# A change to a kernel

A Trainium2 kernel in Tile for eight cores. Each change is traced through the code before it is run; then its result is given, and at the end why.

## The inputs

From the reference program:

~~~python
kernel_name = 'mk_adaln_d2_jaxref_r8_11a483'
~~~

The reference program's inputs, by name, type and shape, before any split over the cores:

~~~text
L0_attn_inputs: bfloat16 [8, 1024, 128]
L0_attn_Wq: bfloat16 [128, 32]
L0_attn_Wk: bfloat16 [128, 32]
L0_attn_Wvdown: bfloat16 [128, 32]
L0_attn_Wvup: bfloat16 [32, 128]
L0_ffn_Wg: bfloat16 [128, 128]
L0_ffn_bg: bfloat16 [128]
L0_ffn_We: bfloat16 [8, 128, 128]
L0_ffn_be: bfloat16 [8, 128]
L0_c: bfloat16 [8, 128]
L0_wmod: bfloat16 [128, 768]
L1_attn_Wq: bfloat16 [128, 128]
L1_attn_Wk: bfloat16 [128, 128]
L1_attn_Wv: bfloat16 [128, 128]
L1_attn_Wout: bfloat16 [128, 128]
L1_attn_bout: bfloat16 [128]
L1_ffn_W1: bfloat16 [8, 512, 128]
L1_ffn_b1: bfloat16 [8, 512]
L1_ffn_W2: bfloat16 [8, 128, 512]
L1_ffn_b2: bfloat16 [8, 128]
L1_c: bfloat16 [8, 128]
L1_wmod: bfloat16 [128, 768]
~~~

## The kernel

This version passes the check below.

~~~python
import numpy as np
import concourse.bass as bass
import concourse.tile as tile
from concourse import mybir
F32 = mybir.dt.float32
BF = mybir.dt.bfloat16
F16 = mybir.dt.float16
U32 = mybir.dt.uint32
ALU = mybir.AluOpType
ACTF = mybir.ActivationFunctionType
AX = mybir.AxisListType
ALL8 = ("core_a", "core_b", "hbm")
NEG = -1e30
EPS = 1e-5
def input_shard_spec():
    return {
        "L0_attn_inputs": (ALL8, None, None),
        "L0_c": (ALL8, None),
        "L1_c": (ALL8, None),
        "L1_ffn_W1": (ALL8, None, None),
        "L1_ffn_b1": (ALL8, None),
        "L1_ffn_W2": (ALL8, None, None),
        "L1_ffn_b2": (ALL8, None),
    }
def _constants():
    ident = np.eye(128, dtype=np.float32)
    cmask = np.where(np.arange(128)[None, :] > np.arange(128)[:, None], NEG, 0.0).astype(np.float32)
    iota8 = np.tile(np.arange(8, dtype=np.float32), (128, 1))
    hm = (np.arange(128)[:, None] // 8 == np.arange(16)[None, :]).astype(np.float32)
    return np.concatenate([ident, cmask, iota8, hm], 1).astype(np.float32)
def kernel(tc, ins, outs):
    nc = tc.nc
    out = outs[0]
    V, S, P, T = nc.vector, nc.scalar, nc.gpsimd, nc.tensor
    consts_np = _constants()
    NC = consts_np.shape[1]
    ctab = nc.inline_tensor(consts_np)
    with (
        tc.sbuf_pool(name="w", bufs=1) as w,
        tc.sbuf_pool(name="big", bufs=1) as big,
        tc.sbuf_pool(name="wk", bufs=4) as wk,
        tc.sbuf_pool(name="pp", bufs=4) as pp,
        tc.psum_pool(name="ps", bufs=1) as ps,
    ):
        mode = {"start": True, "n": 0}
        def mt(dt=F32):
            cols = 512 if dt == F32 else 1024
            if mode["start"]:
                mode["n"] += 1
                if mode["n"] % 4:
                    return ps.tile([128, cols], dt, name="mx", tag="mx", bufs=6, offset=4096)
            return ps.tile([128, cols], dt, name="m", tag="m", bufs=2, offset=0)
        S.preload_act_table_set("natural_log_exp_and_others")
        wz = w.tile([128, 512], BF, name="wz")
        V.memset(wz[:], 0.0)
        def warm(n):
            pz0 = mt()
            for _ in range(n):
                T.matmul(pz0[:], lhsT=wz[:, 0:128], rhs=wz[:], start=True, stop=True)
        warm(11)
        x = big.tile([128, 8, 128], BF, name="x")
        cst = w.tile([128, NC], F32, name="cst")
        csil = w.tile([128, 2], BF, name="csil")
        wm = [w.tile([128, 768], BF, name=f"wm{i}") for i in range(2)]
        xin = ins["L0_attn_inputs"][0].rearrange("(c p) d -> p c d", p=128)
        nc.sync.dma_start(out=x[:, 0:4, :], in_=xin[:, 0:4, :])
        nc.scalar.dma_start(out=wm[0][:], in_=ins["L0_wmod"][:])
        nc.sync.dma_start(out=csil[:, 0:1], in_=ins["L0_c"][:].rearrange("a p -> p a"))
        nc.scalar.dma_start(out=cst[:], in_=ctab[:])
        nc.sync.dma_start(out=x[:, 4:8, :], in_=xin[:, 4:8, :])
        nc.sync.dma_start(out=csil[:, 1:2], in_=ins["L1_c"][:].rearrange("a p -> p a"))
        wq0 = w.tile([128, 96], BF, name="wq0")
        nc.gpsimd.dma_start(out=wq0[:, 0:32], in_=ins["L0_attn_Wq"][:])
        nc.gpsimd.dma_start(out=wq0[:, 32:64], in_=ins["L0_attn_Wk"][:])
        nc.gpsimd.dma_start(out=wq0[:, 64:96], in_=ins["L0_attn_Wvdown"][:])
        wvup = w.tile([32, 128], BF, name="wvup")
        nc.gpsimd.dma_start(out=wvup[:], in_=ins["L0_attn_Wvup"][:])
        wgb = w.tile([128, 128], BF, name="wgb")
        nc.sync.dma_start(out=wgb[:], in_=ins["L0_ffn_Wg"][:])
        we = w.tile([128, 8, 128], BF, name="we")
        nc.sync.dma_start(out=we[:], in_=ins["L0_ffn_We"][:].rearrange("e d f -> d e f"))
        bgp = w.tile([128, 128], BF, name="bgp")
        bep = w.tile([128, 128], BF, name="bep")
        P.memset(bgp[:], 0.0)
        P.memset(bep[:], 0.0)
        nc.gpsimd.dma_start(out=bgp[0:1, :], in_=ins["L0_ffn_bg"][:].rearrange("(a b) -> a b", a=1))
        nc.gpsimd.dma_start(out=bep[0:8, :], in_=ins["L0_ffn_be"][:])
        wl1 = w.tile([128, 4, 128], BF, name="wl1")
        for n, k in enumerate(("Wq", "Wk", "Wv", "Wout")):
            nc.sync.dma_start(out=wl1[:, n, :], in_=ins["L1_attn_" + k][:])
        nc.sync.dma_start(out=wm[1][:], in_=ins["L1_wmod"][:])
        bout = w.tile([128, 128], BF, name="bout")
        nc.sync.dma_start(out=bout[:], in_=ins["L1_attn_bout"][:].rearrange("(a b) -> a b", a=1).to_broadcast([128, 128]))
        b2b = w.tile([128, 128], BF, name="b2b")
        nc.sync.dma_start(out=b2b[:], in_=ins["L1_ffn_b2"][:].to_broadcast([128, 128]))
        w1 = w.tile([128, 4, 128], BF, name="w1")
        nc.sync.dma_start(out=w1[:], in_=ins["L1_ffn_W1"][0].rearrange("(n p) h -> p n h", p=128))
        w2 = w.tile([128, 512], BF, name="w2")
        nc.sync.dma_start(out=w2[:], in_=ins["L1_ffn_W2"][0])
        b1 = w.tile([128, 4], BF, name="b1")
        nc.sync.dma_start(out=b1[:], in_=ins["L1_ffn_b1"][:].rearrange("a (n p) -> p (a n)", p=128))
        identf = cst[:, 0:128]
        cmf = cst[:, 128:256]
        iota8 = cst[:, 256:264]
        hmf = cst[:, 264:280]
        identb = w.tile([128, 128], BF, name="identb")
        V.tensor_copy(identb[:], identf)
        identh = w.tile([128, 128], F16, name="identh")
        V.tensor_copy(identh[:], identf)
        cmb = w.tile([128, 128], BF, name="cmb")
        V.tensor_copy(cmb[:], cmf)
        onesb = w.tile([128, 128], BF, name="onesb")
        V.memset(onesb[:], 1.0)
        e0 = w.tile([128, 128], BF, name="e0")
        V.memset(e0[:], 0.0)
        V.memset(e0[0:1, :], 1.0)
        epst = w.tile([128, 1], F32, name="epst")
        V.memset(epst[:], EPS)
        mhalf = w.tile([128, 1], F32, name="mhalf")
        V.memset(mhalf[:], -0.5)
        m8p = w.tile([128, 4, 128], BF, name="m8p")
        P.memset(m8p[:], 0.0)
        def ln_stats(src, n, tag, act):
            mv = wk.tile([128, n, 2], F32, name="mv" + tag)
            for c in range(n):
                st = wk.tile([128, 6], F32, name="st" + tag)
                V.bn_stats(st[:], src(c))
                V.bn_aggr(mv[:, c, :], st[:])
            rs = wk.tile([128, n], F32, name="rs" + tag)
            if act:
                S.activation(rs[:], mv[:, :, 1], ACTF.Ln, bias=epst[:])
                S.activation(rs[:], rs[:], ACTF.Exp, scale=-0.5)
            else:
                P.tensor_scalar(rs[:], mv[:, :, 1], EPS, 1.0, op0=ALU.add, op1=ALU.mult)
                P.tensor_tensor(rs[:], rs[:], mhalf[:, 0:1].to_broadcast([128, n]), op=ALU.pow)
            return mv, rs
        sil = w.tile([128, 2], F32, name="sil")
        sils = w.tile([128, 2, 2], BF, name="sils")
        colm, gate = [], []
        def silu(l):
            sl = slice(l, l + 1)
            S.activation(sil[:, sl], csil[:, sl], ACTF.Exp, scale=-1.0)
            V.tensor_scalar(sil[:, sl], sil[:, sl], 1.0, None, op0=ALU.add)
            V.reciprocal(sil[:, sl], sil[:, sl])
            V.tensor_tensor(sil[:, sl], sil[:, sl], csil[:, sl], op=ALU.mult)
            V.tensor_copy(sils[:, l, 0:1], sil[:, sl])
            V.tensor_tensor(sils[:, l, 1:2], sil[:, sl], sils[:, l, 0:1], op=ALU.subtract)
        def modulation(l):
            pm = mt()
            for n, k in enumerate((0, 1, 3, 4)):
                for j in range(2):
                    T.matmul(pm[:, n:n + 1], lhsT=wm[l][:, 128 * k:128 * k + 128], rhs=sils[:, l, j:j + 1], start=j == 0, stop=j == 1)
            cm = w.tile([128, 4], F32, name=f"colm{l}")
            V.tensor_copy(cm[:, 0:4:2], pm[:, 0:4:2])
            V.tensor_scalar(cm[:, 1:4:2], pm[:, 1:4:2], 1.0, None, op0=ALU.add)
            colm.append(cm)
            silb = w.tile([128, 2, 128], BF, name=f"silb{l}")
            P.tensor_copy(silb[:], sils[:, l, :].rearrange("p (a b) -> p a b", b=1).to_broadcast([128, 2, 128]))
            pg = mt()
            for n, k in enumerate((2, 5)):
                for j in range(2):
                    T.matmul(pg[:, 128 * n:128 * n + 128], lhsT=silb[:, j, :], rhs=wm[l][:, 128 * k:128 * k + 128], start=j == 0, stop=j == 1)
            g = w.tile([128, 256], F32, name=f"gate{l}")
            sg = wk.tile([128, 256], F32, name="sg")
            V.tensor_scalar(sg[:], pg[:, 0:256], 0.0, 2.0, op0=ALU.is_ge, op1=ALU.mult)
            V.tensor_scalar(sg[:], sg[:], -1.0, None, op0=ALU.add)
            V.tensor_tensor(g[:], pg[:, 0:256], sg[:], op=ALU.mult)
            V.scalar_tensor_tensor(g[:], g[:], 0.25, sg[:], op0=ALU.max, op1=ALU.mult)
            gate.append(g)
        silu(0)
        modulation(0)
        wq3 = w.tile([128, 96], F32, name="wq3")
        wk3 = w.tile([128, 96], F32, name="wk3")
        P.tensor_copy(wq3[:].rearrange("p (r d) -> p r d", r=3), wq0[:, 0:32].rearrange("p (r d) -> p r d", r=1).to_broadcast([128, 3, 32]))
        P.tensor_copy(wk3[:].rearrange("p (r d) -> p r d", r=3), wq0[:, 32:64].rearrange("p (r d) -> p r d", r=1).to_broadcast([128, 3, 32]))
        pw0 = mt(BF)
        T.transpose(pw0[0:32, 0:128], wq0[:, 64:96], identb[:])
        wvdT = w.tile([32, 128], BF, name="wvdT")
        V.tensor_copy(wvdT[:], pw0[0:32, 0:128])
        pwc = mt()
        T.matmul(pwc[:, 0:128], lhsT=wvdT[:], rhs=wvup[:], start=True, stop=True)
        wc = w.tile([128, 128], F32, name="wc")
        V.tensor_tensor(wc[:], pwc[:, 0:128], gate[0][:, 0:128], op=ALU.mult)
        hT = big.tile([128, 1024], F32, name="hT")
        Qst = big.tile([96, 1024], BF, name="Qst")
        Kst = big.tile([96, 1024], BF, name="Kst")
        Vh = big.tile([128, 8, 128], BF, name="Vh")
        Vl = big.tile([128, 8, 128], BF, name="Vl")
        def proj_qk(half):
            sl = slice(512 * half, 512 * half + 512)
            mv, rs = ln_stats(lambda c: x[:, 4 * half + c, :], 4, "a", True)
            pt = mt()
            for cc in range(4):
                c = half * 4 + cc
                xn = wk.tile([128, 128], F32, name="xn")
                V.tensor_scalar(xn[:], x[:, c, :], mv[:, cc, 0:1], rs[:, cc:cc + 1], op0=ALU.subtract, op1=ALU.mult)
                T.transpose(pt[:, 128 * cc:128 * cc + 128], xn[:], identf)
            S.activation(hT[:, sl], pt[:], ACTF.Identity, scale=colm[0][:, 1:2], bias=colm[0][:, 0:1])
            pq = mt()
            T.matmul(pq[0:96, :], lhsT=wq3[:], rhs=hT[:, sl], start=True, stop=True)
            S.copy(Qst[:, sl], pq[0:96, :])
            V.tensor_tensor(Qst[32:64, sl], pq[32:64, :], Qst[32:64, sl], op=ALU.subtract)
            pk = mt()
            T.matmul(pk[0:96, :], lhsT=wk3[:], rhs=hT[:, sl], start=True, stop=True)
            S.copy(Kst[:, sl], pk[0:96, :])
            V.tensor_tensor(Kst[64:96, sl], pk[64:96, :], Kst[64:96, sl], op=ALU.subtract)
        def proj_v(half):
            pv = mt()
            for cc in range(4):
                T.matmul(pv[:, 128 * cc:128 * cc + 128], lhsT=hT[:, 512 * half + 128 * cc:512 * half + 128 * cc + 128], rhs=wc[:], start=True, stop=True)
            vhs = Vh[:, 4 * half:4 * half + 4, :].rearrange("p a b -> p (a b)")
            S.copy(vhs, pv[:])
            V.tensor_tensor(Vl[:, 4 * half:4 * half + 4, :].rearrange("p a b -> p (a b)"), pv[:], vhs, op=ALU.subtract)
        vrb = w.tile([128, 7, 128], F32, name="vrb")
        def v_sums():
            pr = mt()
            for b in range(1, 8):
                T.matmul(pr[:, 0:128], lhsT=onesb[:], rhs=Vh[:, b, :], start=b == 1, stop=b == 7)
            V.tensor_copy(vrb[:, 0, :], pr[:, 0:128])
            cs = w.tile([128, 7, 128], F32, name="cs")
            for a, b in ((1, 4), (4, 7)):
                pr = mt()
                T.matmul(pr[:, 0:128 * (b - a)], lhsT=onesb[:], rhs=Vh[:, a:b, :].rearrange("p a b -> p (a b)"), start=True, stop=True)
                S.copy(cs[:, a:b, :].rearrange("p a b -> p (a b)"), pr[:, 0:128 * (b - a)])
            for i in range(1, 7):
                P.tensor_tensor(vrb[:, i, :], vrb[:, i - 1, :], cs[:, i, :], op=ALU.subtract)
        proj_qk(0)
        wgf = w.tile([128, 128], F32, name="wgf")
        P.tensor_copy(wgf[:], wgb[:])
        hm = w.tile([128, 16, 128], BF, name="hm")
        wT = w.tile([128, 4, 128], BF, name="wT")
        boutg = w.tile([128, 128], F32, name="boutg")
        def l1_weights():
            silu(1)
            modulation(1)
            P.tensor_copy(hm[:], hmf.rearrange("p (a b) -> p a b", b=1).to_broadcast([128, 16, 128]))
            pw = mt(BF)
            for n in range(4):
                T.transpose(pw[:, 128 * n:128 * n + 128], wl1[:, n, :], identb[:])
            V.tensor_copy(wT[:, 0:3, :], pw[:, 0:384].rearrange("p (a b) -> p a b", a=3))
            V.tensor_tensor(wT[:, 3, :], pw[:, 384:512], gate[1][:, 0:128], op=ALU.mult)
            P.tensor_tensor(boutg[:], bout[:], gate[1][:, 0:128], op=ALU.mult)
        def ffn_weights():
            pw2 = mt(BF)
            for n in range(4):
                T.transpose(pw2[:, 128 * n:128 * n + 128], w2[:, 128 * n:128 * n + 128], identb[:])
            w2T = w.tile([128, 512], BF, name="w2T")
            V.tensor_copy(w2T[:], pw2[:, 0:512])
            pf = mt()
            for n in range(4):
                T.matmul(pf[:, 0:128], lhsT=w1[:, n, :], rhs=w2T[:, 128 * n:128 * n + 128], start=n == 0, stop=n == 3)
            wf = w.tile([128, 128], BF, name="wf")
            V.tensor_tensor(wf[:], pf[:, 0:128], gate[1][:, 128:256], op=ALU.mult)
            b1b = w.tile([128, 4, 128], BF, name="b1b")
            P.tensor_copy(b1b[:], b1[:].rearrange("p (a b) -> p a b", b=1).to_broadcast([128, 4, 128]))
            pb = mt()
            for n in range(4):
                T.matmul(pb[:, 0:128], lhsT=b1b[:, n, :], rhs=w2T[:, 128 * n:128 * n + 128], start=n == 0, stop=n == 3)
            bff = w.tile([128, 128], F32, name="bff")
            V.tensor_tensor(bff[:], pb[:, 0:128], b2b[:], op=ALU.add)
            P.tensor_tensor(bff[:], bff[:], gate[1][:, 128:256], op=ALU.mult)
            return wf, bff
        SC = float(32 ** -0.5)
        x2 = big.tile([128, 8, 128], F32, name="x2")
        x2b = big.tile([128, 8, 128], F32, name="x2b")
        QT = big.tile([128, 16, 1024], BF, name="QT")
        KT = big.tile([128, 1024], BF, name="KT")
        V1 = big.tile([128, 8, 16, 9], BF, name="V1")
        P.memset(V1[:], 1.0)
        def l0_chunk(i, early):
            def evac(o_, i_):
                if early:
                    S.copy(o_, i_)
                else:
                    V.tensor_copy(o_, i_)
            def evac_mod(o_, i_, sc, bi):
                if early:
                    S.activation(o_, i_, ACTF.Identity, scale=sc, bias=bi)
                else:
                    V.tensor_scalar(o_, i_, sc, bi, op0=ALU.mult, op1=ALU.add)
            qs = slice(128 * i, 128 * i + 128)
            W = 128 * (i + 1)
            S2 = wk.tile([128, 1024], F32, name="S2", bufs=3)
            m = wk.tile([128, 2], F32, name="mx")
            npc = (W + 511) // 512
            for pc in range(npc):
                w0, w1_ = 512 * pc, min(W, 512 * pc + 512)
                n = w1_ - w0
                pS = mt()
                last = pc == npc - 1
                T.matmul(pS[:, 0:n], lhsT=Qst[:, qs], rhs=Kst[:, w0:w1_], start=True, stop=not last)
                if last:
                    T.matmul(pS[:, n - 128:n], lhsT=identb[:], rhs=cmb[:], start=False, stop=True)
                tz = wk.tile([128, 512], BF, name="tz")
                V.tensor_scalar(tz[:, 0:n], pS[:, 0:n], 0.0, NEG, op0=ALU.is_equal, op1=ALU.mult)
                V.tensor_tensor_reduce(S2[:, w0:w1_], in0=pS[:, 0:n], in1=tz[:, 0:n], scale=1.0,
                                       scalar=(-3e38 if pc == 0 else m[:, 0:1]), op0=ALU.add, op1=ALU.max,
                                       accum_out=m[:, pc:pc + 1])
            yield
            mx = m[:, npc - 1:npc]
            nm = wk.tile([128, 1], F32, name="nm")
            V.tensor_scalar(nm[:], mx, -SC, 0.0, op0=ALU.mult, op1=ALU.add)
            l = wk.tile([128, 1], F32, name="l")
            Pr = wk.tile([128, 1024], F16, name="Pr", bufs=3)
            S.activation(Pr[:, 0:W], S2[:, 0:W], ACTF.Exp, scale=SC, bias=nm[:], accum_out=l[:])
            f = wk.tile([128, 1], F32, name="f")
            P.tensor_scalar(f[:], mx, -1e29, 1.0, op0=ALU.is_lt, op1=ALU.mult)
            if i < 7:
                l2 = wk.tile([128, 1], F32, name="l2")
                P.tensor_scalar(l2[:], f[:], float(1024 - W), l[:], op0=ALU.mult, op1=ALU.add)
                l = l2
            yield
            pt = mt(F16)
            for b in range(i + 1):
                T.transpose(pt[:, 128 * b:128 * b + 128], Pr[:, 128 * b:128 * b + 128], identh[:])
            PT = wk.tile([128, 1024], F16, name="PT", bufs=3)
            evac(PT[:, 0:W], pt[:, 0:W])
            yield
            pa = mt()
            for b in range(i + 1):
                T.matmul(pa[:, 0:128], lhsT=PT[:, 128 * b:128 * b + 128], rhs=Vh[:, b, :], start=b == 0, stop=False)
                T.matmul(pa[:, 0:128], lhsT=PT[:, 128 * b:128 * b + 128], rhs=Vl[:, b, :], start=False, stop=b == i)
            rl = wk.tile([128, 1], F32, name="rl")
            V.reciprocal(rl[:], l[:])
            x1 = wk.tile([128, 128], F32, name="x1")
            if i < 7:
                A = wk.tile([128, 128], F32, name="A")
                V.scalar_tensor_tensor(A[:], vrb[:, i, :], f[:], pa[:, 0:128], op0=ALU.mult, op1=ALU.add)
                V.scalar_tensor_tensor(x1[:], A[:], rl[:], x[:, i, :], op0=ALU.mult, op1=ALU.add)
            else:
                V.scalar_tensor_tensor(x1[:], pa[:, 0:128], rl[:], x[:, i, :], op0=ALU.mult, op1=ALU.add)
            yield
            mv, rs = ln_stats(lambda c: x1[:], 1, "b", early)
            xn = wk.tile([128, 128], F32, name="xn2")
            V.tensor_scalar(xn[:], x1[:], mv[:, 0, 0:1], rs[:], op0=ALU.subtract, op1=ALU.mult)
            pt = mt()
            T.transpose(pt[:, 0:128], xn[:], identf)
            h2 = wk.tile([128, 128], F32, name="h2")
            evac_mod(h2[:], pt[:, 0:128], colm[0][:, 3:4], colm[0][:, 2:3])
            h2b = wk.tile([128, 128], BF, name="h2b")
            P.tensor_copy(h2b[:], h2[:])
            yield
            pl = mt()
            T.matmul(pl[:, 0:128], lhsT=h2[:], rhs=wgf[:], start=True, stop=False)
            T.matmul(pl[:, 0:128], lhsT=e0[:], rhs=bgp[:], start=False, stop=True)
            mx8 = wk.tile([128, 8], F32, name="mx8")
            V.max(mx8[:], pl[:, 0:128])
            ix8 = wk.tile([128, 8], U32, name="ix8")
            V.max_index(ix8[:], mx8[:], pl[:, 0:128])
            ng = wk.tile([128, 1], F32, name="ng")
            V.tensor_scalar(ng[:], mx8[:, 0:1], -1.0, 0.0, op0=ALU.mult, op1=ALU.add)
            je = wk.tile([128, 128], F32, name="je")
            pz = wk.tile([128, 1], F32, name="pz")
            S.activation(je[:], pl[:, 0:128], ACTF.Exp, bias=ng[:], accum_out=pz[:])
            pr_ = wk.tile([128, 1], F32, name="pr_")
            V.reciprocal(pr_[:], pz[:])
            V.tensor_single_scalar(ix8[:, 0:1], ix8[:, 0:1], 7, op=ALU.bitwise_and)
            ixf = wk.tile([128, 1], F32, name="ixf")
            V.tensor_copy(ixf[:], ix8[:, 0:1])
            m8 = wk.tile([128, 8], F32, name="m8")
            V.tensor_scalar(m8[:], iota8, ixf[:], pr_[:], op0=ALU.is_equal, op1=ALU.mult)
            yield
            mp = m8p[:, i % 4, :]
            P.tensor_copy(mp[:, 0:8], m8[:])
            pmt = mt(BF)
            T.transpose(pmt[:, 0:128], mp, identb[:])
            m8T = wk.tile([128, 128], BF, name="m8T")
            evac(m8T[:], pmt[:, 0:128])
            gm = wk.tile([128, 8, 128], BF, name="gm")
            for hf in range(2):
                pg = mt()
                T.matmul(pg[:], lhsT=h2b[:], rhs=we[:, 4 * hf:4 * hf + 4, :].rearrange("p a b -> p (a b)"), start=True, stop=True)
                V.tensor_tensor(gm[:, 4 * hf:4 * hf + 4, :], pg[:].rearrange("p (a b) -> p a b", a=4),
                                m8[:, 4 * hf:4 * hf + 4].rearrange("p (a b) -> p a b", b=1).to_broadcast([128, 4, 128]),
                                op=ALU.mult)
            yield
            py = mt()
            for e in range(8):
                T.matmul(py[:, 0:128], lhsT=identb[:], rhs=gm[:, e, :], start=e == 0, stop=False)
            T.matmul(py[:, 0:128], lhsT=m8T[:], rhs=bep[:], start=False, stop=True)
            yg = wk.tile([128, 128], F32, name="yg")
            V.scalar_tensor_tensor(yg[:], py[:, 0:128], 0.0, gate[0][:, 128:256], op0=ALU.max, op1=ALU.mult)
            V.tensor_tensor(x2[:, i, :], yg[:], x1[:], op=ALU.add)
            P.tensor_tensor(x2b[:, i, :], x2[:, i, :], boutg[:], op=ALU.add)
            yield
            mv, rs = ln_stats(lambda c: x2[:, i, :], 1, "c", early)
            xb = wk.tile([128, 128], BF, name="xb")
            V.tensor_scalar(xb[:], x2[:, i, :], mv[:, 0, 0:1], rs[:], op0=ALU.subtract, op1=ALU.mult)
            ptb = mt(BF)
            T.transpose(ptb[:, 0:128], xb[:], identb[:])
            hb = wk.tile([128, 128], BF, name="hb")
            evac_mod(hb[:], ptb[:, 0:128], colm[1][:, 1:2], colm[1][:, 0:1])
            yield
            pqk = mt()
            T.matmul(pqk[:, 0:128], lhsT=wT[:, 0, :], rhs=hb[:], start=True, stop=True)
            T.matmul(pqk[:, 128:256], lhsT=wT[:, 1, :], rhs=hb[:], start=True, stop=True)
            T.matmul(pqk[:, 256:384], lhsT=hb[:], rhs=wT[:, 2, :], start=True, stop=True)
            qb = wk.tile([128, 128], BF, name="qb")
            evac(qb[:], pqk[:, 0:128])
            evac(KT[:, qs], pqk[:, 128:256])
            evac(V1[:, i, :, 0:8], pqk[:, 256:384].rearrange("p (h d) -> p h d", h=16))
            for eng, h0 in ((V, 0), (P, 10)):
                h1 = 10 if h0 == 0 else 16
                eng.tensor_tensor(QT[:, h0:h1, qs], qb[:].rearrange("p (a b) -> p a b", a=1).to_broadcast([128, h1 - h0, 128]), hm[:, h0:h1, :], op=ALU.mult)
        SC1 = float(8 ** -0.5)
        mine = big.tile([128, 8, 128], BF, name="mine")
        def exps(pS):
            Pt = pp.tile([128, 1024], BF, name="Pt")
            S.activation(Pt[:], pS[:], ACTF.Exp, scale=SC1)
            return Pt
        def tail(i, acc, co, last):
            a3 = acc[:, co:co + 144].rearrange("p (h d) -> p h d", h=16)
            r16 = wk.tile([128, 16], F32, name="r16")
            V.reciprocal(r16[:], a3[:, :, 8])
            an = wk.tile([128, 16, 8], BF, name="an")
            V.tensor_tensor(an[:], a3[:, :, 0:8], r16[:].rearrange("p (a b) -> p a b", b=1).to_broadcast([128, 16, 8]), op=ALU.mult)
            pt = mt(BF)
            T.transpose(pt[:, 0:128], an[:].rearrange("p a b -> p (a b)"), identb[:])
            aT = wk.tile([128, 128], BF, name="aT")
            V.tensor_copy(aT[:], pt[:, 0:128])
            py = mt()
            T.matmul(py[:, 0:128], lhsT=aT[:], rhs=wT[:, 3, :], start=True, stop=True)
            x3 = wk.tile([128, 128], F32, name="x3")
            V.tensor_tensor(x3[:], py[:, 0:128], x2b[:, i, :], op=ALU.add)
            mv, rs = ln_stats(lambda c: x3[:], 1, "d", last)
            x3b = wk.tile([128, 128], F32, name="x3b")
            P.tensor_tensor(x3b[:], x3[:], bff[:], op=ALU.add)
            xb = wk.tile([128, 128], BF, name="xb2")
            V.tensor_scalar(xb[:], x3[:], mv[:, 0, 0:1], rs[:], op0=ALU.subtract, op1=ALU.mult)
            ptb = mt(BF)
            T.transpose(ptb[:, 0:128], xb[:], identb[:])
            hb = wk.tile([128, 128], BF, name="hb2")
            V.tensor_scalar(hb[:], ptb[:, 0:128], colm[1][:, 3:4], colm[1][:, 2:3], op0=ALU.mult, op1=ALU.add)
            pz_ = mt()
            T.matmul(pz_[:, 0:128], lhsT=hb[:], rhs=wf[:], start=True, stop=True)
            V.tensor_tensor(mine[:, i, :], pz_[:, 0:128], x3b[:], op=ALU.add)
        def gather(c0, c1):
            n = c1 - c0
            ev = big.tile([128, 8, n * 128], BF, name=f"every{c0}")
            mh = mine[:, c0:c1, :].rearrange("p a b -> p (a b)")
            with tc.collective(replica_groups=[list(range(8))], shared_outs=[ev[:]], sems=1) as cc:
                (recv,) = cc.sems
                inc = cc.remote_dma_broadcast_einops(ev[:], mh, remote_sem=recv, repeat="R p f -> S p R f")
                cc.wait_inc(recv, inc, acquire=[ev[:]])
            for c in range(n):
                nc.sync.dma_start(out=out[:, 128 * (c0 + c):128 * (c0 + c) + 128, :].rearrange("r p d -> p r d"),
                                  in_=ev[:, :, 128 * c:128 * c + 128])
        accs = {}
        pend = []
        done = {}
        def pv(t):
            qc, kc, h0, Pt = t
            acc, co, first = accs[qc]
            for jj in range(8):
                h = h0 + jj
                st = accs["fresh"].pop(id(acc), False)
                T.matmul(acc[:, co + 9 * h:co + 9 * h + 9], lhsT=Pt[:, 128 * jj:128 * jj + 128], rhs=V1[:, kc, h, :],
                         start=st, stop=done[qc] == 15 and jj == 7, skip_group_check=True)
            done[qc] += 1
            if done[qc] == 16:
                finish_chunk(qc)
        accs["fresh"] = {}
        def finish_chunk(qc):
            tail(qc, accs[qc][0], accs[qc][1], qc == 7)
            if qc in (2, 5):
                gather(qc - 2, qc + 1)
            elif qc > 5:
                gather(qc, qc + 1)
        def open_acc(qcs):
            acc = ps.tile([128, 512], F32, name="acc", tag="acc", bufs=2, offset=12288)
            accs["fresh"][id(acc)] = True
            for n, qc in enumerate(qcs):
                accs[qc] = (acc, 144 * n, n == 0)
                done[qc] = 0
        def unit(u):
            qc, kc, h0 = u
            pS = ps.tile([128, 1024], F32, name="pS", tag="S", bufs=2, offset=4096)
            for jj in range(2):
                T.matmul(pS[:, 512 * jj:512 * jj + 512], lhsT=KT[:, 128 * kc:128 * kc + 128],
                         rhs=QT[:, h0 + 4 * jj:h0 + 4 * jj + 4, 128 * qc:128 * qc + 128], start=True, stop=True)
            Pt = exps(pS)
            pend.append((qc, kc, h0, Pt))
            if len(pend) > 2:
                pv(pend.pop(0))
        queue = []
        def arrive(t):
            if t < 6:
                pairs = [(q, t) for q in range(t)] + [(t, k) for k in range(t + 1)]
            elif t == 7:
                pairs = [(q, k) for q in range(6) for k in (6, 7)]
                pairs += [(q, k) for q in (6, 7) for k in range(8)]
            else:
                pairs = []
            queue.extend((q, k, h0) for q, k in pairs for h0 in (0, 8))
        def drain(n):
            while n and queue:
                u = queue.pop(0)
                if u == (0, 0, 0):
                    open_acc((0, 1, 2))
                if u[0] == 3 and 3 not in accs:
                    open_acc((3, 4, 5))
                if u[0] in (6, 7) and u[0] not in accs:
                    open_acc((u[0],))
                unit(u)
                n -= 1
        gens = {i: l0_chunk(i, i < 3) for i in range(8)}
        NST, D = 10, 3
        for step in range(D * 7 + NST):
            for i in range(8):
                if 0 <= step - D * i < NST:
                    next(gens[i], None)
                    if step - D * i == NST - 1:
                        arrive(i)
            if step == 0:
                proj_qk(1)
            elif step == 1:
                proj_v(0)
                proj_v(1)
                v_sums()
            elif step == 3:
                l1_weights()
            elif step == NST - 1:
                mode["start"] = False
            if step >= NST - 1:
                drain(3)
        wf, bff = ffn_weights()
        drain(10 ** 6)
        while pend:
            pv(pend.pop(0))
~~~

## The check

Each version is built for the chip and then run in the instruction-level simulator with its race detector on. The run must end, and the outputs must be finite and agree with the reference within bounds. A version can fail by a data race, a semaphore race, a deadlock, NaN or inf, wrong values, a read of memory that it has not written, or a refusal by the build. The simulator fills memory that was never written with NaN and refuses most reads of bytes that still belong to an earlier tile. Tile gives a tile its slot at its first write; tiles of one tag take their slots in the order in which the code first writes them, while other ready work may be reordered; a deadlock over slots is found when the kernel is built.

## Change 1, to the kernel above

~~~diff
--- before.py
+++ after.py
@@ -1,3 +1,4 @@
+import heapq
 import numpy as np
 import concourse.bass as bass
 import concourse.tile as tile
@@ -106,9 +107,9 @@
         identb = w.tile([128, 128], BF, name="identb")
         V.tensor_copy(identb[:], identf)
         identh = w.tile([128, 128], F16, name="identh")
-        V.tensor_copy(identh[:], identf)
+        S.copy(identh[:], identf)
         cmb = w.tile([128, 128], BF, name="cmb")
-        V.tensor_copy(cmb[:], cmf)
+        S.copy(cmb[:], cmf)
         onesb = w.tile([128, 128], BF, name="onesb")
         V.memset(onesb[:], 1.0)
         e0 = w.tile([128, 128], BF, name="e0")
@@ -119,7 +120,6 @@
         mhalf = w.tile([128, 1], F32, name="mhalf")
         V.memset(mhalf[:], -0.5)
         m8p = w.tile([128, 4, 128], BF, name="m8p")
-        P.memset(m8p[:], 0.0)
         def ln_stats(src, n, tag, act):
             mv = wk.tile([128, n, 2], F32, name="mv" + tag)
             for c in range(n):
@@ -155,7 +155,7 @@
             V.tensor_scalar(cm[:, 1:4:2], pm[:, 1:4:2], 1.0, None, op0=ALU.add)
             colm.append(cm)
             silb = w.tile([128, 2, 128], BF, name=f"silb{l}")
-            P.tensor_copy(silb[:], sils[:, l, :].rearrange("p (a b) -> p a b", b=1).to_broadcast([128, 2, 128]))
+            V.tensor_copy(silb[:], sils[:, l, :].rearrange("p (a b) -> p a b", b=1).to_broadcast([128, 2, 128]))
             pg = mt()
             for n, k in enumerate((2, 5)):
                 for j in range(2):
@@ -169,8 +169,8 @@
             gate.append(g)
         silu(0)
         modulation(0)
-        wq3 = w.tile([128, 96], F32, name="wq3")
-        wk3 = w.tile([128, 96], F32, name="wk3")
+        wq3 = w.tile([128, 96], BF, name="wq3")
+        wk3 = w.tile([128, 96], BF, name="wk3")
         P.tensor_copy(wq3[:].rearrange("p (r d) -> p r d", r=3), wq0[:, 0:32].rearrange("p (r d) -> p r d", r=1).to_broadcast([128, 3, 32]))
         P.tensor_copy(wk3[:].rearrange("p (r d) -> p r d", r=3), wq0[:, 32:64].rearrange("p (r d) -> p r d", r=1).to_broadcast([128, 3, 32]))
         pw0 = mt(BF)
@@ -186,7 +186,9 @@
         Kst = big.tile([96, 1024], BF, name="Kst")
         Vh = big.tile([128, 8, 128], BF, name="Vh")
         Vl = big.tile([128, 8, 128], BF, name="Vl")
-        def proj_qk(half):
+        hh = big.tile([128, 1024], BF, name="hh")
+        hl = big.tile([128, 1024], BF, name="hl")
+        def norm_t(half):
             sl = slice(512 * half, 512 * half + 512)
             mv, rs = ln_stats(lambda c: x[:, 4 * half + c, :], 4, "a", True)
             pt = mt()
@@ -195,13 +197,19 @@
                 xn = wk.tile([128, 128], F32, name="xn")
                 V.tensor_scalar(xn[:], x[:, c, :], mv[:, cc, 0:1], rs[:, cc:cc + 1], op0=ALU.subtract, op1=ALU.mult)
                 T.transpose(pt[:, 128 * cc:128 * cc + 128], xn[:], identf)
-            S.activation(hT[:, sl], pt[:], ACTF.Identity, scale=colm[0][:, 1:2], bias=colm[0][:, 0:1])
+            S.activation(hh[:, sl], pt[:], ACTF.Identity, scale=colm[0][:, 1:2], bias=colm[0][:, 0:1])
+            V.tensor_scalar(hT[:, sl], pt[:], colm[0][:, 1:2], colm[0][:, 0:1], op0=ALU.mult, op1=ALU.add)
+            V.tensor_tensor(hl[:, sl], hT[:, sl], hh[:, sl], op=ALU.subtract)
+        def proj_qk(half):
+            sl = slice(512 * half, 512 * half + 512)
             pq = mt()
-            T.matmul(pq[0:96, :], lhsT=wq3[:], rhs=hT[:, sl], start=True, stop=True)
+            pk = mt()
+            T.matmul(pq[0:96, :], lhsT=wq3[:], rhs=hh[:, sl], start=True, stop=False)
+            T.matmul(pk[0:96, :], lhsT=wk3[:], rhs=hh[:, sl], start=True, stop=False)
+            T.matmul(pq[0:96, :], lhsT=wq3[:], rhs=hl[:, sl], start=False, stop=True)
+            T.matmul(pk[0:96, :], lhsT=wk3[:], rhs=hl[:, sl], start=False, stop=True)
             S.copy(Qst[:, sl], pq[0:96, :])
             V.tensor_tensor(Qst[32:64, sl], pq[32:64, :], Qst[32:64, sl], op=ALU.subtract)
-            pk = mt()
-            T.matmul(pk[0:96, :], lhsT=wk3[:], rhs=hT[:, sl], start=True, stop=True)
             S.copy(Kst[:, sl], pk[0:96, :])
             V.tensor_tensor(Kst[64:96, sl], pk[64:96, :], Kst[64:96, sl], op=ALU.subtract)
         def proj_v(half):
@@ -224,7 +232,6 @@
                 S.copy(cs[:, a:b, :].rearrange("p a b -> p (a b)"), pr[:, 0:128 * (b - a)])
             for i in range(1, 7):
                 P.tensor_tensor(vrb[:, i, :], vrb[:, i - 1, :], cs[:, i, :], op=ALU.subtract)
-        proj_qk(0)
         wgf = w.tile([128, 128], F32, name="wgf")
         P.tensor_copy(wgf[:], wgb[:])
         hm = w.tile([128, 16, 128], BF, name="hm")
@@ -240,7 +247,7 @@
             V.tensor_copy(wT[:, 0:3, :], pw[:, 0:384].rearrange("p (a b) -> p a b", a=3))
             V.tensor_tensor(wT[:, 3, :], pw[:, 384:512], gate[1][:, 0:128], op=ALU.mult)
             P.tensor_tensor(boutg[:], bout[:], gate[1][:, 0:128], op=ALU.mult)
-        def ffn_weights():
+        def ffn_weights(fw):
             pw2 = mt(BF)
             for n in range(4):
                 T.transpose(pw2[:, 128 * n:128 * n + 128], w2[:, 128 * n:128 * n + 128], identb[:])
@@ -259,14 +266,13 @@
             bff = w.tile([128, 128], F32, name="bff")
             V.tensor_tensor(bff[:], pb[:, 0:128], b2b[:], op=ALU.add)
             P.tensor_tensor(bff[:], bff[:], gate[1][:, 128:256], op=ALU.mult)
-            return wf, bff
+            fw[0], fw[1] = wf, bff
         SC = float(32 ** -0.5)
         x2 = big.tile([128, 8, 128], F32, name="x2")
         x2b = big.tile([128, 8, 128], F32, name="x2b")
         QT = big.tile([128, 16, 1024], BF, name="QT")
         KT = big.tile([128, 1024], BF, name="KT")
         V1 = big.tile([128, 8, 16, 9], BF, name="V1")
-        P.memset(V1[:], 1.0)
         def l0_chunk(i, early):
             def evac(o_, i_):
                 if early:
@@ -296,10 +302,10 @@
                 V.tensor_tensor_reduce(S2[:, w0:w1_], in0=pS[:, 0:n], in1=tz[:, 0:n], scale=1.0,
                                        scalar=(-3e38 if pc == 0 else m[:, 0:1]), op0=ALU.add, op1=ALU.max,
                                        accum_out=m[:, pc:pc + 1])
-            yield
             mx = m[:, npc - 1:npc]
             nm = wk.tile([128, 1], F32, name="nm")
             V.tensor_scalar(nm[:], mx, -SC, 0.0, op0=ALU.mult, op1=ALU.add)
+            yield
             l = wk.tile([128, 1], F32, name="l")
             Pr = wk.tile([128, 1024], F16, name="Pr", bufs=3)
             S.activation(Pr[:, 0:W], S2[:, 0:W], ACTF.Exp, scale=SC, bias=nm[:], accum_out=l[:])
@@ -329,10 +335,10 @@
                 V.scalar_tensor_tensor(x1[:], A[:], rl[:], x[:, i, :], op0=ALU.mult, op1=ALU.add)
             else:
                 V.scalar_tensor_tensor(x1[:], pa[:, 0:128], rl[:], x[:, i, :], op0=ALU.mult, op1=ALU.add)
-            yield
             mv, rs = ln_stats(lambda c: x1[:], 1, "b", early)
             xn = wk.tile([128, 128], F32, name="xn2")
             V.tensor_scalar(xn[:], x1[:], mv[:, 0, 0:1], rs[:], op0=ALU.subtract, op1=ALU.mult)
+            yield
             pt = mt()
             T.transpose(pt[:, 0:128], xn[:], identf)
             h2 = wk.tile([128, 128], F32, name="h2")
@@ -349,6 +355,7 @@
             V.max_index(ix8[:], mx8[:], pl[:, 0:128])
             ng = wk.tile([128, 1], F32, name="ng")
             V.tensor_scalar(ng[:], mx8[:, 0:1], -1.0, 0.0, op0=ALU.mult, op1=ALU.add)
+            yield
             je = wk.tile([128, 128], F32, name="je")
             pz = wk.tile([128, 1], F32, name="pz")
             S.activation(je[:], pl[:, 0:128], ACTF.Exp, bias=ng[:], accum_out=pz[:])
@@ -359,9 +366,9 @@
             V.tensor_copy(ixf[:], ix8[:, 0:1])
             m8 = wk.tile([128, 8], F32, name="m8")
             V.tensor_scalar(m8[:], iota8, ixf[:], pr_[:], op0=ALU.is_equal, op1=ALU.mult)
-            yield
             mp = m8p[:, i % 4, :]
             P.tensor_copy(mp[:, 0:8], m8[:])
+            yield
             pmt = mt(BF)
             T.transpose(pmt[:, 0:128], mp, identb[:])
             m8T = wk.tile([128, 128], BF, name="m8T")
@@ -382,10 +389,10 @@
             V.scalar_tensor_tensor(yg[:], py[:, 0:128], 0.0, gate[0][:, 128:256], op0=ALU.max, op1=ALU.mult)
             V.tensor_tensor(x2[:, i, :], yg[:], x1[:], op=ALU.add)
             P.tensor_tensor(x2b[:, i, :], x2[:, i, :], boutg[:], op=ALU.add)
-            yield
             mv, rs = ln_stats(lambda c: x2[:, i, :], 1, "c", early)
             xb = wk.tile([128, 128], BF, name="xb")
             V.tensor_scalar(xb[:], x2[:, i, :], mv[:, 0, 0:1], rs[:], op0=ALU.subtract, op1=ALU.mult)
+            yield
             ptb = mt(BF)
             T.transpose(ptb[:, 0:128], xb[:], identb[:])
             hb = wk.tile([128, 128], BF, name="hb")
@@ -414,26 +421,34 @@
             V.reciprocal(r16[:], a3[:, :, 8])
             an = wk.tile([128, 16, 8], BF, name="an")
             V.tensor_tensor(an[:], a3[:, :, 0:8], r16[:].rearrange("p (a b) -> p a b", b=1).to_broadcast([128, 16, 8]), op=ALU.mult)
+            yield
             pt = mt(BF)
             T.transpose(pt[:, 0:128], an[:].rearrange("p a b -> p (a b)"), identb[:])
             aT = wk.tile([128, 128], BF, name="aT")
             V.tensor_copy(aT[:], pt[:, 0:128])
+            yield
             py = mt()
             T.matmul(py[:, 0:128], lhsT=aT[:], rhs=wT[:, 3, :], start=True, stop=True)
             x3 = wk.tile([128, 128], F32, name="x3")
             V.tensor_tensor(x3[:], py[:, 0:128], x2b[:, i, :], op=ALU.add)
             mv, rs = ln_stats(lambda c: x3[:], 1, "d", last)
             x3b = wk.tile([128, 128], F32, name="x3b")
-            P.tensor_tensor(x3b[:], x3[:], bff[:], op=ALU.add)
+            P.tensor_tensor(x3b[:], x3[:], fw[1][:], op=ALU.add)
             xb = wk.tile([128, 128], BF, name="xb2")
             V.tensor_scalar(xb[:], x3[:], mv[:, 0, 0:1], rs[:], op0=ALU.subtract, op1=ALU.mult)
+            yield
             ptb = mt(BF)
             T.transpose(ptb[:, 0:128], xb[:], identb[:])
             hb = wk.tile([128, 128], BF, name="hb2")
             V.tensor_scalar(hb[:], ptb[:, 0:128], colm[1][:, 3:4], colm[1][:, 2:3], op0=ALU.mult, op1=ALU.add)
+            yield
             pz_ = mt()
-            T.matmul(pz_[:, 0:128], lhsT=hb[:], rhs=wf[:], start=True, stop=True)
+            T.matmul(pz_[:, 0:128], lhsT=hb[:], rhs=fw[0][:], start=True, stop=True)
             V.tensor_tensor(mine[:, i, :], pz_[:, 0:128], x3b[:], op=ALU.add)
+            if i in (2, 5):
+                gather(i - 2, i + 1)
+            elif i > 5:
+                gather(i, i + 1)
         def gather(c0, c1):
             n = c1 - c0
             ev = big.tile([128, 8, n * 128], BF, name=f"every{c0}")
@@ -461,11 +476,9 @@
                 finish_chunk(qc)
         accs["fresh"] = {}
         def finish_chunk(qc):
-            tail(qc, accs[qc][0], accs[qc][1], qc == 7)
-            if qc in (2, 5):
-                gather(qc - 2, qc + 1)
-            elif qc > 5:
-                gather(qc, qc + 1)
+            g = tail(qc, accs[qc][0], accs[qc][1], qc == 7)
+            for dt in TAIL:
+                at(clock["t"] + dt, lambda: next(g, None))
         def open_acc(qcs):
             acc = ps.tile([128, 512], F32, name="acc", tag="acc", bufs=2, offset=12288)
             accs["fresh"][id(acc)] = True
@@ -482,48 +495,62 @@
             pend.append((qc, kc, h0, Pt))
             if len(pend) > 2:
                 pv(pend.pop(0))
-        queue = []
-        def arrive(t):
-            if t < 6:
-                pairs = [(q, t) for q in range(t)] + [(t, k) for k in range(t + 1)]
-            elif t == 7:
-                pairs = [(q, k) for q in range(6) for k in (6, 7)]
-                pairs += [(q, k) for q in (6, 7) for k in range(8)]
-            else:
-                pairs = []
-            queue.extend((q, k, h0) for q, k in pairs for h0 in (0, 8))
-        def drain(n):
-            while n and queue:
-                u = queue.pop(0)
-                if u == (0, 0, 0):
-                    open_acc((0, 1, 2))
-                if u[0] == 3 and 3 not in accs:
-                    open_acc((3, 4, 5))
-                if u[0] in (6, 7) and u[0] not in accs:
-                    open_acc((u[0],))
-                unit(u)
-                n -= 1
-        gens = {i: l0_chunk(i, i < 3) for i in range(8)}
-        NST, D = 10, 3
-        for step in range(D * 7 + NST):
-            for i in range(8):
-                if 0 <= step - D * i < NST:
-                    next(gens[i], None)
-                    if step - D * i == NST - 1:
-                        arrive(i)
-            if step == 0:
-                proj_qk(1)
-            elif step == 1:
-                proj_v(0)
-                proj_v(1)
-                v_sums()
-            elif step == 3:
-                l1_weights()
-            elif step == NST - 1:
-                mode["start"] = False
-            if step >= NST - 1:
-                drain(3)
-        wf, bff = ffn_weights()
-        drain(10 ** 6)
-        while pend:
-            pv(pend.pop(0))
+        heap = []
+        clock = {"t": 0.0, "seq": 0}
+        TAIL = (0.0, 1.2, 2.4, 5.0, 6.2)
+        EARLY = (0.0, 1.4, 2.2, 3.0, 5.2, 6.2, 7.2, 8.2, 10.0, 12.5, 13.5)
+        LATE = (0.0, 3.8, 5.6, 7.0, 10.6, 11.8, 14.0, 15.8, 18.0, 21.0, 22.2)
+        T0 = 15.5
+        START = (0.0, 2.0, 4.5, 10.0, 22.0, 36.0, 49.0, 61.0)
+        UNIT = 0.95
+        def at(t, fn):
+            clock["seq"] += 1
+            heapq.heappush(heap, (t, clock["seq"], fn))
+        def run():
+            while heap:
+                t, _, fn = heapq.heappop(heap)
+                clock["t"] = t
+                fn()
+        pairs = []
+        for t in range(6):
+            pairs += [(q, t) for q in range(t)] + [(t, k) for k in range(t + 1)]
+        pairs += [(q, k) for q in range(6) for k in (6, 7)]
+        pairs += [(q, k) for q in (6, 7) for k in range(8)]
+        units = [(q, k, h0) for q, k in pairs for h0 in (0, 8)]
+        def issue(u):
+            if u[0] not in accs:
+                open_acc({0: (0, 1, 2), 3: (3, 4, 5)}.get(u[0], (u[0],)))
+            unit(u)
+            if u == units[-1]:
+                while pend:
+                    pv(pend.pop(0))
+        fw = {}
+        norm_t(0)
+        proj_qk(0)
+        P.memset(m8p[:], 0.0)
+        at(0.1, lambda: norm_t(1))
+        at(0.2, lambda: proj_v(0))
+        at(0.3, lambda: proj_v(1))
+        at(0.4, v_sums)
+        at(6.0, l1_weights)
+        at(6.1, lambda: P.memset(V1[:], 1.0))
+        at(9.0, lambda: proj_qk(1))
+        for i in range(8):
+            g = l0_chunk(i, i < 3)
+            for dt in (EARLY if i < 3 else LATE):
+                at(START[i] + dt, lambda g=g: next(g, None))
+        region = []
+        def steady():
+            mode["start"] = False
+            m = tc.manual_schedule(engines={mybir.EngineType.PE, mybir.EngineType.Activation})
+            m.__enter__()
+            region.append(m)
+        at(T0 - 0.01, steady)
+        at(T0 + 10.0, lambda: ffn_weights(fw))
+        ready = [START[i] + (EARLY if i < 3 else LATE)[-1] + 0.05 for i in range(8)]
+        tu = T0
+        for u in units:
+            tu = max(tu + UNIT, ready[u[0]], ready[u[1]])
+            at(tu, lambda u=u: issue(u))
+        run()
+        region[0].__exit__(None, None, None)
~~~

### Trace

1. Hunks in order.
 - `import heapq`.
 - `identh` and `cmb` are now written by `S.copy`; the `m8p` and `V1` memsets move later.
 - `silb` is written on VectorE. `wq3`/`wk3` become bf16.
 - New `hh`, `hl` bf16 [128,1024]; `proj_qk` splits into `norm_t` and `proj_qk`, with `pq` and `pk` open together.
 - `ffn_weights(fw)` fills a dict; `tail` reads `fw[0]`, `fw[1]`.
 - The yields of `l0_chunk` move and one is added; `tail` becomes a generator that ends with `gather`.
 - The step loop becomes a heap of timed callbacks, and a `manual_schedule` region covers PE and Activation from 15.49 on.

2. Constants. `S.copy(cmb[:], cmf)` casts fp32 to bf16 from SBUF to SBUF. −1e30 fits bf16's exponent range, and the 0/1 identity is exact in fp16. ScalarE may read and write SBUF, so both operands are legal. VectorE writing `silb` has one SBUF input at partition 0. Nothing is wrong here.

3. Does the Q/K projection still compute the same thing? `hh` is the bf16 rounding of scale·pt+bias, `hT` holds the fp32 value, and `hl = hT - hh`. The weights `wq0` are bf16 already, so bf16 `wq3` loses nothing. hh+hl keeps about 16 to 17 bits. `Qst` and `Kst` are themselves hi/lo bf16 splits, so the extra error is of their size. `proj_v` still uses the fp32 `hT`. A routing flip at `V.max_index` would need a near tie of that size, which makes it unlikely but not excluded.

4. Are `pq` and `pk` safe as interleaved groups? The order is start pq, start pk, add pq, add pk. Each `mt()` is a full 2 KiB tile, hence its own bank. The Trainium skill's PSUM page says `first_mm` clears only its own bank, over the quadrants written. pk's start therefore leaves pq's bits alone. `pt` is read by both ScalarE and VectorE; Tile serializes accesses by two engines to one bank.

5. Do segment counts match the time lists? `l0_chunk` yields after `nm`, `l`/`l2`, `PT`, `xn2`, `h2b`, `ng`, `mp`, `gm`, `xb` and `hb`: 10 yields, 11 segments. `EARLY` and `LATE` each hold 11 values. `tail` yields after `an`, `aT`, `xb2` and `hb2`: 4 yields, 5 segments, and `TAIL` holds 5. The last `next` runs the `mine` write and `gather`. Closures: `g=g` and `u=u` are bound per trip. In `finish_chunk`, `g` is local to each call, so its lambda sees the right generator.

6. First trips in heap order. Before the heap runs, `norm_t(0)`, `proj_qk(0)` and the `m8p` memset are traced.
 - t=0.0: chunk 0 segment 0 reads `Qst`/`Kst` columns 0:128, which half 0 wrote.
 - 0.1 to 0.4: `norm_t(1)`, `proj_v(0)`, `proj_v(1)`, `v_sums`. After these, `Vh`, `Vl` and `vrb` are first read by chunk 0 segment 3 at 3.0.
 - 6.0: `l1_weights` makes `boutg`, `wT`, `hm`, `gate[1]` and `colm[1]`. Their first readers are chunk 0 at 10.0 (`x2b`), 12.5 and 13.5.
 - 6.1: the `V1` memset, before `evac(V1[...])` at 13.5, so column 8 keeps its ones.
 - 7.2: chunk 0 writes `mp`, after the memset.
 - 9.0: `proj_qk(1)`. Chunk 3 starts at 10.0 and needs only columns 0:512; chunk 4 at 22.0 is the first reader of half 1.
 Every new order puts the writer first.

7. Middle trips. `ffn_weights(fw)` runs at 25.5. The first `tail` needs 16 units of chunk 0, including k=7, whose ready time is 61+22.2+0.05=83.25. So `fw` is filled well before `fw[1][:]` is read. A unit uses chunks q and k at `ready` = last segment + 0.05, so `KT`, `QT` and `V1` are traced before it.

8. Can a slot be demanded before its holder's last access in the code? With PE and Activation in written order, that could be a deadlock.
 - `S2` (bufs=3) lives segment 0 to 1: chunks 0, 1 and 2 hold it 0–1.4, 2–3.4 and 4.5–5.9. The late ones hold it 3.8 each, with starts at least 12 apart.
 - `x1` (bufs=4) lives segment 3 to 8: chunk 0 3.0–10.0, chunk 1 5.0–12.0, chunk 2 7.5–14.5, chunk 3 17.0–28.0. At most three are live.
 - `Pr`, `PT`, `l`, `f` and `m8` span one or two segments each, so fewer.
 - Tails of chunks 0 to 5 are four units apart, 3.8. `x3b` lives from 2.4 to 6.2, also 3.8, so about two at once against four slots.
 - `Pt` has 4 slots and `pend` holds at most 3.
 No tag is oversubscribed.

9. PSUM. From 15.49 `mt()` returns only `m`, banks 0 and 1. `S` has two tiles of two banks, 2 to 5; `acc` takes banks 6 and 7. The first unit is at 16.45. Does any `mx` tile outlive 15.49? Every `mt()` tile is created, filled and read within one segment, so in the code all `mx` accesses precede the first `S` and `acc` writes. No region segment needs more than two live `m` tiles; `gm`'s two `pg` tiles fit.

10. `acc` tiles: (0,1,2), (3,4,5), (6), (7) on two slots. `open_acc((6,))` comes after chunk 2's last unit plus 12 more units. `tail` segment 0, the last reader of `acc`, is scheduled at the finishing time +0.0 and so precedes the next unit. Chunk 5 finishes two units into chunk 6, before chunk 7 opens. In-order PE keeps the single `start=True` first in each bank; later column groups find clear bits and overwrite.

11. Last trips. `issue` of (7,7,8) flushes `pend`, which brings `done[7]` to 16, and `finish_chunk(7)` pushes five more heap entries that `run()` drains. `gather(0,3)` runs in chunk 2's last segment, after those of chunks 0 and 1; `gather(3,6)` likewise after 3 and 4. The four collectives keep their order and their ranges of `mine`. The region is closed after `run()`.

12. Space: `hh` and `hl` add 4096 bytes per partition and bf16 `wq3`/`wk3` give back 384. A rough sum is w 35, big 82, wk 73 and pp 8, about 198 thousand bytes against about 212,800 usable. The margin is well above 5 KiB.

13. How `manual_schedule` treats a `tc.collective` inside it is not in the printed lines. The Trainium skill does not say, so nothing is rested on it.

14. Forecast. No missing writer, slot cycle or bank overlap was found. The riskiest new access is the hand-ordered PE stream taking banks 2 to 7 for `S` and `acc`; `mode["start"] = False` at 15.49, before the first unit at 16.45, closes it. Remaining doubt lies in the region around the collectives and in a rounding-induced routing flip. A pass is expected.

Verdict before the run: it passes the check (chance of passing: 82 in 100).

### Result

The version passed the check.

## Why change 1 passed

A near version read memory that it had not written, or went out of bounds:

~~~text
concourse.bass_interp.WorkerFailure: Worker process crashed during simulation: 1 (exit code 1), 2 (exit code 1), 3 (exit code 1), 4 (exit code 1), 5 (exit code 1), 6 (exit code 1), 7 (exit code 1), 8 (exit code 1)
Worker 1 raised RuntimeError: Attempt to read data for sbuf tensor KT_245 (id: 57) accessed memory that's uninitialized
(The other workers' errors are in this exception's `raised`, and on stderr.)
~~~

From that version to this one:

~~~diff
--- before.py
+++ after.py
@@ -502,5 +502,5 @@
         LATE = (0.0, 3.8, 5.6, 7.0, 10.6, 11.8, 14.0, 15.8, 18.0, 21.0, 22.2)
         T0 = 15.5
-        START = (0.0, 2.0, 4.5, 11.0, 24.0, 38.0, 54.0, 67.0)
+        START = (0.0, 2.0, 4.5, 10.0, 22.0, 36.0, 49.0, 61.0)
         UNIT = 0.95
         def at(t, fn):
@@ -537,6 +537,6 @@
         at(9.0, lambda: proj_qk(1))
         for i in range(8):
-            g = l0_chunk(i, i < 2)
-            for dt in (EARLY if i < 2 else LATE):
+            g = l0_chunk(i, i < 3)
+            for dt in (EARLY if i < 3 else LATE):
                 at(START[i] + dt, lambda g=g: next(g, None))
         region = []
@@ -548,6 +548,9 @@
         at(T0 - 0.01, steady)
         at(T0 + 10.0, lambda: ffn_weights(fw))
-        for n, u in enumerate(units):
-            at(T0 + UNIT * n, lambda u=u: issue(u))
+        ready = [START[i] + (EARLY if i < 3 else LATE)[-1] + 0.05 for i in range(8)]
+        tu = T0
+        for u in units:
+            tu = max(tu + UNIT, ready[u[0]], ready[u[1]])
+            at(tu, lambda u=u: issue(u))
         run()
         region[0].__exit__(None, None, None)
~~~

The easiest place to break is the read of `KT`, `QT` and `V1` by `unit` and `pv`. Tile takes its dependencies from the order in which the code emits accesses. A matmul on `KT[:, 128 * kc:...]` emitted before `evac(KT[:, qs], ...)` therefore has no writer to wait for.

In the near version, units came at `T0 + UNIT * n`, with nothing tying them to the chunks. Chunk 2 was late there: its last segment ran at 4.5+22.2=26.7. Unit n=8, the first of pair (0,2), ran at 15.5+7.6=23.1 and read columns 256:384. The message names `KT`; that this pair is the first is likely, since it is the earliest inversion. Chunks 3 (33.2 against 32.6), 4 (46.2 against 45.9) and 7 (89.2 against 85.8) were inverted too.

Here chunk 2 is early and ends at 18.0. `tu = max(tu + UNIT, ready[u[0]], ready[u[1]])` keeps every unit after its chunks. With the new `START` the `ready` terms never bind: first uses fall at 16.45, 18.35, 24.05, 33.55, 46.85, 63.95, 84.85 and 86.75, against ready times 13.55, 15.55, 18.05, 32.25, 44.25, 58.25, 71.25 and 83.25. The new times alone give the order, and the `max` guarantees it. The rule comes from the code; the message agrees.

On a chip. No chip run of this version is shown, and a pass in the simulator leaves that open.

The trace in hindsight. The forecast was right. Step 7 decided it: "`ready` = last segment + 0.05, so `KT`, `QT` and `V1` is traced before it" in substance, the exact property the near version lacked. Step 14 nevertheless ranks the PSUM handover as riskiest.

Three harmless slips. Step 8 says "`Pr`, `PT`, `l`, `f` and `m8` span one or two segments each"; `f` and `l` (the tile `l2` in chunks 0 to 6) are written in segment 1 and read in segment 3, so three, still within four slots. Step 9 says "Every `mt()` tile is created, filled and read within one segment"; `pl` is filled in segment 5 and read again by `S.activation(je[:], pl[:, 0:128], ...)` in segment 6, across the added yield, and `pz0` in `warm` is written and never read. The conclusion of step 9 stands: chunk 2's `pl` lives from 10.7 to 11.7, before 15.49, and the next, chunk 3's, from 21.8 to 24.0 in tag `m`. Step 6 counts `gate[1]` among the tiles first read by chunk 0; its readers are `l1_weights` itself and `ffn_weights` at 25.5, both after its write.

The pass settles, for the simulator and the check's inputs, step 13's doubt about collectives inside `manual_schedule` and step 3's routing flip.

To carry over. When a step loop that queued work on arrival becomes a timed emission schedule, compare each consumer's emission time with its producers' last segment, chunk by chunk, and look for a line such as the `max` over `ready` that ties them.
